# A change to a kernel

A Trainium2 kernel in Tile. Each change is traced through the code before it is run; then its result is given, and at the end why.

## The inputs

From the reference program:

~~~python
kernel_name = 'mk_perceiver_d1_seqx_r2_7e8c6c'
~~~

The reference program's inputs, by name, type and shape:

~~~text
x: float32 [4, 128, 1024]
ctx_2048: float32 [4, 2048, 1024]
L0_xattn_Wq: float32 [1024, 1024]
L0_xattn_bq: float32 [1024]
L0_xattn_Wkv: float32 [1024, 2048]
L0_xattn_bkv: float32 [2048]
L0_xattn_Wp: float32 [1024, 1024]
L0_xattn_bp: float32 [1024]
L0_attn_Wq: float32 [1024, 1024]
L0_attn_bq: float32 [1024]
L0_attn_Wk: float32 [1024, 1024]
L0_attn_bk: float32 [1024]
L0_attn_Wv: float32 [1024, 1024]
L0_attn_bv: float32 [1024]
L0_attn_Wo: float32 [1024, 1024]
L0_attn_bo: float32 [1024]
L0_ffn_gate_up_packed: int32 [5632, 128]
L0_ffn_gate_up_scales: float16 [8, 5632]
L0_ffn_down_packed: int32 [1024, 352]
L0_ffn_down_scales: float16 [22, 1024]
~~~

## The kernel

This version passes the check below. Parts that the changes do not touch are left out, as marked.

~~~python
import math
from contextlib import ExitStack
import numpy as np
import concourse.bass as bass
import concourse.tile as tile
from concourse import bass_isa, mybir
from concourse._compat import with_exitstack
from concourse.bass import ts
from concourse.masks import make_causal_mask, make_identity
F32 = mybir.dt.float32
BF16 = mybir.dt.bfloat16
F16 = mybir.dt.float16
I32 = mybir.dt.int32
I16 = mybir.dt.int16
F32R = mybir.dt.float32r
AF = mybir.ActivationFunctionType
ALU = mybir.AluOpType
AX = mybir.AxisListType
PSUM = bass.MemoryType.PSUM
DRAM = bass.MemoryType.DRAM
P = 128
B, S, C = 4, 128, 1024
NT = B * S // P
NC = C // P
H, D = 16, 64
NP = H // 2
NK = 4 * 2048
KB = NK // 512
KT = NK // P
KC = 2048
NKC = NK // KC
SC = 1024
NSC = NK // SC
NEC = 2
EC = NK // NEC
LAG_T = NSC + 4
LAG_V = NSC + 7
COPIES_DVE = (0, 4)
INNER = 2816
WORDS = INNER // 8
NI = INNER // P
WHOLE = 2
REST = (NI - 8 * WHOLE) // 2
ROUND = 12582912.0
LOWEST = -3.0e38
F16_UNITS = 16777216.0
UP = 4096.0
# ... lines 48 to 50 left out
def tile_perceiver(
    ctx: ExitStack,
    tc: tile.TileContext,
    x,
    ctxT,
    xWq,
    xbq,
    xWkv,
    xbkv,
    xWp,
    xbp,
# ... lines 62 to 76 left out
):
    nc = tc.nc
    const = ctx.enter_context(tc.tile_pool(name="const", bufs=1))
    dram = ctx.enter_context(tc.tile_pool(name="dram", bufs=1, space=DRAM))
    ident = const.tile([P, P], F32, name="ident")
    make_identity(nc, ident)
    k_d = [dram.tile([H, 2, D, KC // 2], BF16, name=f"k_d{c}") for c in range(NKC)]
    sk_d = [dram.tile([H, KC], F32, name=f"sk_d{c}") for c in range(NKC)]
    v_d = dram.tile([NK, C], F32, name="v_d")
    sv_d = dram.tile([1, C], F32, name="sv_d")
    vq_d = dram.tile([NP, P, KT, P], F16, name="vq_d")
    gu_d = dram.tile([2 * NI, P, NC, P], F32, name="gu_d")
    dn_d = dram.tile([2, NI // 2, P, 2, 512], F32, name="dn_d")
    def load_row(pool, row, n, name):
        t = pool.tile([P, n], F32, name=name)
        nc.sync.dma_start(out=t, in_=row.partition_broadcast(P))
        return t
    def transpose_into(psum, dst, src, columns, scale=1.0):
        for g in range(2):
            pt = psum.tile([P, 4, P], F32, name="pt", tag="pt", bufs=2)
            for i in range(4):
                nc.tensor.transpose(pt[:, i, :], columns(src, 4 * g + i), ident)
            nc.scalar.mul(dst[:, 4 * g : 4 * g + 4, :], pt, scale)
    def chunk(src, k):
        return src[:, ts(k, P)]
    def layernorm(pool, xt, xn):
        st = pool.tile([P, 2, nc.vector.BN_STATS_DIM], F32, name="ln_st", tag="ln_st", bufs=2)
        for i in range(2):
            nc.vector.bn_stats(st[:, i, :], xt[:, ts(i, 512)])
        mv = pool.tile([P, 2], F32, name="ln_mv", tag="ln_mv", bufs=2)
        nc.vector.bn_aggr(mv, st)
        rstd = pool.tile([P, 1], F32, name="ln_rstd", tag="ln_rstd", bufs=2)
        nc.vector.tensor_scalar_add(rstd, mv[:, 1:2], 1e-5)
        nc.scalar.activation(rstd, rstd, AF.Sqrt)
        nc.vector.reciprocal(rstd, rstd)
        nc.vector.tensor_scalar(xn, xt, mv[:, 0:1], rstd, ALU.subtract, ALU.mult)
    def matmul_chunks(ps, lhs, rhs):
        for k in range(NC):
            nc.tensor.matmul(ps, lhsT=lhs(k), rhs=rhs(k), start=(k == 0), stop=(k == NC - 1))
    def split(src, hi, lo, df):
        split_hi(src, hi)
        split_lo(src, hi, lo, df)
    def split_hi(src, hi):
        nc.scalar.mul(hi, src, 1.0 - 0.5 / UP)
    def split_lo(src, hi, lo, df):
        nc.vector.tensor_tensor(lo, src, hi, ALU.subtract)
        nc.vector.scalar_tensor_tensor(df, lo, -1.0 - UP, src, ALU.mult, ALU.add)
    def matmul_halves(a, b, lhs, rhs):
        for k in range(NC):
            for i, ps in enumerate((a, a, b)):
                nc.tensor.matmul(
                    ps,
                    lhsT=lhs(i, k),
                    rhs=rhs(i, k),
                    start=(k == 0 and i != 1),
                    stop=(k == NC - 1 and i != 0),
                )
    def heads(t):
        return t.rearrange("p (h d) -> p h d", d=D)
    def quantise(pool, val, n, s_out, out_b, pre=1.0):
        am = pool.tile([P, n], F32, name="am", tag="am", bufs=2)
        nc.vector.tensor_reduce(am, heads(val), AX.X, ALU.max, apply_absolute_value=True)
        if pre != 1.0:
            nc.vector.tensor_scalar_mul(am, am, pre)
        nc.vector.tensor_scalar(s_out, am, 1.0 / 127.0, 1e-8, ALU.mult, ALU.max)
        rs = pool.tile([P, n], F32, name="rs", tag="rs", bufs=2)
        nc.vector.reciprocal(rs, s_out)
        if pre != 1.0:
            nc.vector.tensor_scalar_mul(rs, rs, pre)
        sc = pool.tile([P, n * D], F32, name="qsc", tag="qsc", bufs=1)
        nc.vector.tensor_tensor(
            heads(sc), heads(val), rs.unsqueeze(2).to_broadcast([P, n, D]), ALU.mult
        )
        nc.vector.tensor_scalar(out_b, sc, ROUND, ROUND, ALU.add, ALU.subtract)
    xq = ExitStack()
    qpool = xq.enter_context(tc.tile_pool(name="qpool", bufs=1, side="right"))
    qT = qpool.tile([P, H, NT * P], BF16, name="qT")
    sq = qpool.tile([P, NT, H], F32, name="sq")
    nsq = qpool.tile([P, NT, H], F32, name="nsq")
    kvstack = ExitStack()
    kv_w = kvstack.enter_context(tc.tile_pool(name="kv_w", bufs=1))
    ident_b = kv_w.tile([P, P], BF16, name="ident_b")
    make_identity(nc, ident_b)
    sk = kv_w.tile([P, NKC, H, KC // P], F32, name="sk")
    vmax = kv_w.tile([P, C], F32, name="vmax", tag="vmax")
    nc.vector.memset(vmax, 0.0)
    w_src = xWkv.rearrange("(k p) n -> p k n", p=P)
    def load_halves(i):
        w3 = []
        for k in range(NC):
            raw = kv_w.tile([P, C], F32, name="w_raw", tag="w_raw", bufs=2)
            nc.sync.dma_start(out=raw, in_=w_src[:, k, ts(i, C)])
            parts = [
                kv_w.tile([P, C], F32R, name=f"w_{n}", tag=f"w_{n}", bufs=NC) for n in "hld"
            ]
            split(raw, *parts)
            nc.scalar.mul(parts[1], parts[1], UP)
            w3.append(parts)
        bias = kv_w.tile([P, C], F32, name="bkv", tag="bkv")
        nc.sync.dma_start(out=bias, in_=xbkv[ts(i, C)].partition_broadcast(P))
        return w3, bias
    with tc.tile_pool(name="q_w", bufs=1) as q_w, tc.tile_pool(
        name="q_ps", bufs=2, space=PSUM
    ) as q_ps:
        xts = []
        for t in range(NT):
            xt = q_w.tile([P, C], F32, name=f"xt{t}", tag="xt", bufs=2)
            nc.sync.dma_start(out=xt, in_=x[ts(t, P), :])
            xts.append(xt)
        wq_src = xWq.rearrange("(k p) n -> p k n", p=P)
        wqs = {}
        for n in range(2):
            for k in range(NC):
                wqs[n, k] = q_w.tile([P, 512], F32, name=f"wq{n}_{k}", tag="wq", bufs=NC + 1)
                nc.sync.dma_start(out=wqs[n, k], in_=wq_src[:, k, ts(n, 512)])
        bq = load_row(q_w, xbq, C, "bq")
        halves = load_halves(1)
        xnTs = []
        for t in range(NT):
            xn = q_w.tile([P, C], F32, name=f"xn{t}", tag="xn", bufs=1)
            layernorm(q_w, xts[t], xn)
            xnT = q_w.tile([P, NC, P], F32, name=f"xnT{t}")
            transpose_into(q_ps, xnT, xn, chunk)
            xnTs.append(xnT)
        for n in range(2):
            for t in range(NT):
                ps = q_ps.tile([P, 512], F32, name="q_ps_t", tag="ps")
                matmul_chunks(ps, lambda k: xnTs[t][:, k, :], lambda k: wqs[n, k])
                qf = q_w.tile([P, 512], F32, name="qf", tag="qf", bufs=2)
                nc.vector.tensor_tensor(qf, ps, bq[:, ts(n, 512)], ALU.add)
                qi = q_w.tile([P, 512], BF16, name="qi", tag="qi", bufs=2)
                quantise(q_w, qf, 8, sq[:, t, ts(n, 8)], qi, pre=1.0 / math.sqrt(D))
                pt = q_ps.tile([P, 4, P], BF16, name="q_pt", tag="ptb")
                for p in range(4):
                    nc.tensor.transpose(pt[:, p, :], qi[:, ts(p, P)], ident_b)
                for j in range(2):
                    rows = slice(D * j, D * j + D)
                    nc.scalar.copy(qT[rows, 8 * n + j : 8 * n + 8 : 2, ts(t, P)], pt[rows])
        nc.vector.tensor_scalar_mul(nsq, sq, -1.0)
        nc.scalar.dma_start(out=qT[D:P, 0:H:2, :], in_=qT[0:D, 0:H:2, :])
        nc.scalar.dma_start(out=qT[0:D, 1:H:2, :], in_=qT[D:P, 1:H:2, :])
    kv_c = kvstack.enter_context(tc.tile_pool(name="kv_c", bufs=2))
    kv_t = kvstack.enter_context(tc.tile_pool(name="kv_t", bufs=2))
    kv_ps = kvstack.enter_context(tc.tile_pool(name="kv_ps", bufs=6, space=PSUM))
    tokens = {}
    def load_tokens(s):
        if s < 2 * KT:
            raw = kv_c.tile([P, NC, P], F32, name="c_raw", tag="c_raw")
            nc.sync.dma_start(out=raw, in_=ctxT[s % KT])
            c3 = [kv_c.tile([P, NC, P], F32R, name=f"c_{n}", tag=f"c_{n}") for n in "hld"]
            split(raw, *c3)
            tokens[s] = c3
    def project_tile(s, halves):
        w3, bias = halves
        load_tokens(s + 1)
        c3 = tokens.pop(s)
        f = kv_t.tile([P, C], F32, name="f", tag="f", bufs=2)
        for n in range(2):
            cols = ts(n, 512)
            a = kv_ps.tile([P, 512], F32, name="kv_a", tag="ps")
            b = kv_ps.tile([P, 512], F32, name="kv_b", tag="ps")
            matmul_halves(a, b, lambda i, k: c3[i][:, k, :], lambda i, k: w3[k][i][:, cols])
            fa = kv_t.tile([P, 512], F32, name="fa", tag="fa")
            nc.scalar.mul(fa, a, 1.0 + 1.0 / UP)
            nc.vector.scalar_tensor_tensor(f[:, cols], b, -1.0 / UP, fa, ALU.mult, ALU.add)
        nc.vector.tensor_tensor(f, f, bias, ALU.add)
        return f
    shifts = kv_w.tile([P, 2], I32, name="shifts")
    nc.sync.dma_start(out=shifts, in_=nibbles)
    def load_words(src, rows, cols, g_src, g0):
        words = kv_t.tile([P, 512], I32, name="words", tag="ki")
        scales = kv_t.tile([P, 512], F16, name="scales", tag="scales")
        n = rows.stop - rows.start
        for at in range(0, P, n):
            nc.sync.dma_start(out=words[at : at + n, :], in_=src[rows, cols])
        for g in range(8):
            nc.sync.dma_start(
                out=scales[ts(g, 16), :],
                in_=g_src[g0 + g % (n // 16), cols].partition_broadcast(16),
            )
        return words, scales
    def expand(words, scales, by, n, dst):
        bits = kv_t.tile([P, C], I32, name="bits", tag="vl")
        b3 = bits.rearrange("p (i n) -> p i n", n=n)
        for i, shift in enumerate(by):
            nc.vector.tensor_scalar(
                b3[:, i, :], words, shift, 3, ALU.logical_shift_left, ALU.arith_shift_right
            )
        nc.vector.tensor_scalar(bits, bits, FP4_BITS, None, ALU.bitwise_and)
        w = kv_w.tile([P, C], F32, name="w_ffn", tag="w_raw", bufs=2)
        nc.vector.tensor_tensor(
            w.rearrange("p (i n) -> p i n", n=n),
            b3.bitcast(F16).rearrange("p i (n two) -> p i n two", two=2)[:, :, :, 1],
            scales.unsqueeze(1).to_broadcast([P, len(by), n]),
            ALU.mult,
        )
        nc.gpsimd.dma_start(out=dst, in_=w.rearrange("p (i n) -> p i n", n=n))
    def ffn_weights():
        for u in range(2 * NI):
            if u % 4 == 0:
                words, scales = load_words(gu_packed, slice(0, P), ts(u // 4, 512), gu_scales, 0)
            cols = ts(u % 4, P)
            by = [28 - 4 * i for i in range(8)]
            yield expand(words[:, cols], scales[:, cols], by, P, gu_d[u])
        for n in range(2):
            cols = ts(n, 512)
            for i in range(WHOLE):
                words, scales = load_words(dn_packed, slice(P * i, P * i + P), cols, dn_scales, 8 * i)
                for k in range(0, 8, 2):
                    by = [28 - 4 * k, 24 - 4 * k]
                    yield expand(words, scales, by, 512, dn_d[n, 4 * i + k // 2])
            for q in range(REST):
                w0 = P * WHOLE + 32 * q
                words, scales = load_words(
                    dn_packed, slice(w0, w0 + 32), cols, dn_scales, 8 * WHOLE + 2 * q
                )
                by = [shifts[:, i : i + 1] for i in range(2)]
                yield expand(words, scales, by, 512, dn_d[n, 4 * WHOLE + q])
    load_tokens(0)
    steps = ffn_weights()
    for tt in range(KT):
        f = project_tile(tt, halves)
        for _ in range(2 if tt in (KT // 3, 2 * KT // 3) else 1):
            next(steps, None)
        va = kv_t.tile([P, C], F32, name="va", tag="qsc", bufs=1)
        nc.scalar.activation(va, f, AF.Abs)
        nc.vector.tensor_tensor(vmax, vmax, va, ALU.max)
        nc.gpsimd.dma_start(out=v_d[ts(tt, P), :], in_=f)
    halves = load_halves(0)
    vall = kv_t.tile([P, C], F32, name="vall", tag="qsc", bufs=1)
    nc.gpsimd.partition_all_reduce(vall, vmax, P, bass_isa.ReduceOp.max)
    nc.vector.tensor_scalar(vall, vall, 1.0 / 127.0, 1e-8, ALU.mult, ALU.max)
    rsv = kv_w.tile([P, C], F32, name="rsv", tag="vmax")
    nc.vector.reciprocal(rsv, vall)
    nc.gpsimd.dma_start(out=sv_d, in_=vall[0:1, :])
    vls = {}
    def load_v(tt):
        if tt < KT:
            vls[tt] = kv_t.tile([P, C], F32, name="vl", tag="vl", bufs=2)
            nc.gpsimd.dma_start(out=vls[tt], in_=v_d[ts(tt, P), :])
    def quantise_v(tt):
        if tt % 2 == 0:
            vls["q"] = kv_t.tile([P, NP, 2, P], F16, name="vq", tag="vq", bufs=1)
        vl, vq = vls.pop(tt), vls["q"]
        nc.vector.tensor_tensor(vl, vl, rsv, ALU.mult)
        nc.vector.tensor_scalar(
            vq[:, :, tt % 2, :],
            vl.rearrange("n (p d) -> n p d", d=P),
            ROUND,
            ROUND,
            ALU.add,
            ALU.subtract,
        )
        load_v(tt + 2)
        if tt % 2 == 1:
            nc.gpsimd.dma_start(
                out=vq_d[:, :, tt - 1 : tt + 1, :].rearrange("p n i d -> n p (i d)"),
                in_=vq.rearrange("n p i d -> n p (i d)"),
            )
    def key_scales(c):
        row = kv_t.tile([P, P, 2], F32, name="sk_row", tag="sk_row", bufs=1)
        for e in range(2):
            pt = kv_ps.tile([P, P], F32, name="sk_pt", tag="ps")
            nc.tensor.transpose(
                pt, sk[:, c].rearrange("p h (i e) -> p e h i", e=2)[:, e], ident
            )
            nc.scalar.copy(row[:, :, e], pt)
        nc.gpsimd.dma_start(
            out=sk_d[c].rearrange("h (i n) -> (h i) n", n=2 * P), in_=row.rearrange("p n e -> p (n e)")
        )
    load_v(0)
    load_v(1)
    for tt in range(KT):
        f = project_tile(KT + tt, halves)
        if tt % 2 == 0:
            kst = kv_t.tile([P, NP, 256], BF16, name="kst", tag="kst", bufs=1)
        ki = kv_t.tile([P, C], BF16, name="ki", tag="ki")
        tiles = KC // P
        c, at_tile = divmod(tt, tiles)
        quantise(kv_t, f, H, sk[:, c, :, at_tile], ki)
        pt = kv_ps.tile([P, NP, P], BF16, name="kv_pt", tag="ptb", bufs=2)
        for p in range(NP):
            nc.tensor.transpose(pt[:, p, :], ki[:, ts(p, P)], ident_b)
        nc.scalar.copy(kst.rearrange("p h (n e) -> p h n e", e=2)[:, :, :, tt % 2], pt)
        quantise_v(tt)
        if tt % 2 == 1:
            group, block = divmod(at_tile // 2, SC // 256)
            half, at_block = divmod(block, SC // 512)
            at_key = 512 * group + 256 * at_block
            for j in range(2):
                nc.gpsimd.dma_start(
                    out=k_d[c][j:H:2, half, :, at_key : at_key + 256].rearrange("p d n -> d p n"),
                    in_=kst[D * j : D * j + D],
                )
        if at_tile == 2 and c > 0:
            key_scales(c - 1)
    key_scales(NKC - 1)
    kvstack.close()
    opool_s = ExitStack()
    opool = opool_s.enter_context(tc.tile_pool(name="opool", bufs=1))
    xo = [opool.tile([P, NT, 512], F32, name=f"xo{n}", tag=f"x{n}") for n in range(2)]
    both = opool.tile([P, 2, C], F32, name="sv_bp", tag="x2")
    sv, bp = both[:, 0, :], both[:, 1, :]
    nc.sync.dma_start(out=sv, in_=sv_d[0].partition_broadcast(P))
    nc.sync.dma_start(out=bp, in_=xbp.partition_broadcast(P))
    with tc.tile_pool(name="at", bufs=2) as at, tc.tile_pool(
        name="at_s", bufs=4
    ) as small, tc.tile_pool(name="sc_ps", bufs=2, space=PSUM) as sc_ps, tc.tile_pool(
        name="at_ps", bufs=3, space=PSUM
    ) as at_ps:
        kts, vqs, sks = {}, {}, {}
        def load_keys(h, c):
            kt = at.tile([P, KC // 2], BF16, name=f"kt{h}_{c}", tag="kt", bufs=5)
            nc.sync.dma_start(out=kt, in_=k_d[c][h].rearrange("f d n -> (f d) n"))
            kts[h, c] = kt
        def load_values(p):
            vq = at.tile([P, KT, P], F16, name=f"vq{p}", tag="vq")
            for c in range(NKC):
                part = ts(c, KT // NKC)
                nc.gpsimd.dma_start(out=vq[:, part, :], in_=vq_d[p, :, part, :])
            vqs[p] = vq
        def load_scales(h, g):
            t = at.tile([P, SC], F32, name=f"sk{h}_{g}", tag="sk", bufs=9)
            c, half = divmod(g, 2)
            nc.sync.dma_start(out=t, in_=sk_d[c][h, ts(half, SC)].partition_broadcast(P))
            sks[h, g] = t
        units = [(h, t) for h in range(H) for t in range(NT)]
        state, avs, sums = {}, {}, {}
        def scores(n, g):
            h, t = units[n]
            if g == 0:
                mx = small.tile([P, NSC], F32, name="mx", tag="mx")
                state[n] = {"mx": mx, "e": [], "a": []}
            if g % (NSC // NEC) == 0:
                e = at.tile([P, EC], F32, name="e", tag="e", bufs=3)
                state[n]["e"].append(e)
            ps = sc_ps.tile([P, SC], F32, name="sc", tag="sc")
# ... lines 414 to 432 left out
        def maximum(n):
            h, t = units[n]
            st = state[n]
            m = st["m"] = small.tile([P, 1], F32, name="m", tag="m")
            nc.vector.tensor_reduce(m, st["mx"], AX.X, ALU.max)
            nc.vector.tensor_scalar(
                m, m, nsq[:, t, h : h + 1], math.log(255.0), ALU.mult, ALU.add
            )
            if t == 0:
                sums[h] = small.tile([P, NT, NEC], F32, name="sum", tag="sum")
        def exponentials(n, c):
            h, t = units[n]
            st = state[n]
            a = at.tile([P, EC], I16, name="a", tag="a", bufs=3)
# ... lines 447 to 455 left out
        def transposes(n, g):
            a = state[n]["a"][g // (NSC // NEC)].bitcast(F32)
            at_word = SC // 2 * (g % (NSC // NEC))
            pt = at_ps.tile([P, SC // 256, P], F32, name="a_pt", tag="a_pt")
            for i in range(SC // 256):
                nc.tensor.transpose(
                    pt[:, i, :], a[:, at_word + P * i : at_word + P * i + P], ident
                )
            aT = at.tile([P, SC // 256, P], I32, name="aT", tag="aT", bufs=6)
            copy = nc.vector.tensor_copy if g in COPIES_DVE else nc.scalar.copy
            copy(aT, pt.bitcast(I32))
            state[n]["aT", g] = aT
        def values(n, g):
            h, t = units[n]
            p, j = divmod(h, 2)
            if t == 0 and g == 0:
                avs[h] = at_ps.tile([P, NT, D], F32, name="av", tag="av", bufs=1)
# ... lines 473 to 485 left out
            if t == NT - 1:
                r = small.tile([P, NT], F32, name="r", tag="r")
# ... lines 488 to 507 left out
        def at_step(s):
            return divmod(s, NSC) if 0 <= s < n_steps else None
# ... lines 510 to 531 left out
    xpool = ctx.enter_context(tc.tile_pool(name="xpool", bufs=1, side="right"))
    x1 = xpool.tile([P, NT, C], F32, name="x1")
    sa_s = ExitStack()
    x3_s = ExitStack()
    x3pool = x3_s.enter_context(tc.tile_pool(name="x3pool", bufs=1, side="right"))
    x3 = [x3pool.tile([P, NT, NC, P], F32R, name=f"x3_{c}") for c in "hld"]
    sa = sa_s.enter_context(tc.tile_pool(name="sa", bufs=1))
    sa_d = sa_s.enter_context(tc.tile_pool(name="sa_d", bufs=6))
    sa_f = sa_s.enter_context(tc.tile_pool(name="sa_f", bufs=1))
    sa_w = sa_s.enter_context(tc.tile_pool(name="sa_w", bufs=6))
    sa_ps = sa_s.enter_context(tc.tile_pool(name="sa_ps", bufs=2, space=PSUM))
    agenda = []
    def do(step, fn, *args):
        agenda.append((step, len(agenda), fn, args))
    PARTS = [(xWp, 0), (xWp, 1), (aWv, 0), (aWq, 0), (aWk, 0), (aWq, 1), (aWk, 1), (aWv, 1)]
    PARTS += [(aWo, 0), (aWo, 1)]
    GROUP = NC
    PART = NT * GROUP
# ... lines 550 to 554 left out
    def load_first(k):
        tag = "qT" if k < 4 else ("kT" if k < 6 else "aT")
        w = sa_f.tile([P, 512], F32, name=f"wp0_{k}", tag=tag, bufs=4 if k < 4 else 2)
        nc.sync.dma_start(out=w, in_=w_src2[0][:, k, :])
        w_first[k] = w
    def load_x(t):
        nc.sync.dma_start(out=x1[:, t, :], in_=x[ts(t, P), :])
    def load_bias(b, n):
        row = sa.tile([P, 512], F32, name="row", tag="row", bufs=3)
        nc.sync.dma_start(out=row, in_=b[ts(n, 512)].partition_broadcast(P))
        return row
    def load_pair(h, kp):
        raw = sa_f.tile([P, 2, 512], F32, name="w_raw", tag="w_raw", bufs=2)
        nc.sync.dma_start(out=raw, in_=w_src2[h][:, 2 * kp : 2 * kp + 2, :])
        live["raw", h, kp] = raw
    def split_pair_hi(h, kp):
        w3s[h, kp] = [
            pool.tile([P, 2, 512], F32R, name=f"sw_{c}", tag=f"sw_{c}")
            for pool, c in ((sa_w, "h"), (sa_w, "l"), (sa_d, "d"))
        ]
        split_hi(live["raw", h, kp], w3s[h, kp][0])
    def split_pair(h, kp):
        split_lo(live.pop(("raw", h, kp)), *w3s[h, kp])
    def add_row(t, n, row):
        nc.gpsimd.tensor_tensor(x1[:, t, ts(n, 512)], x1[:, t, ts(n, 512)], row, ALU.add)
    def first_transposes(t):
        xoT = sa.tile([P, NC, P], F32, name="xoT", tag="sc", bufs=3)
        for g in range(2):
            pt = sa_ps.tile([P, 4, P], F32, name="pt", tag="pt", bufs=3)
            for i in range(4):
                nc.tensor.transpose(pt[:, i, :], xo[g][:, t, ts(i, P)], ident)
            nc.scalar.copy(xoT[:, ts(g, 4), :], pt)
        live["xoT", t] = xoT
    def first_split(t):
        hi, lo, df = (x[:, t] for x in x3)
        split(live["xoT", t], hi, lo, df)
        nc.scalar.mul(lo, lo, UP)
    def split_transposes(t, g, chunks):
        pt = sa_ps.tile([P, 4, P], F32, name="pt", tag="pt", bufs=3)
        for i, c in enumerate(chunks):
            nc.tensor.transpose(pt[:, i, :], c, ident)
        hi, lo, df = (x[:, t, ts(g, 4), :] for x in x3)
        split(pt, hi, lo, df)
        nc.scalar.mul(lo, lo, UP)
    def first_step(t, k):
        if k == 0:
            acc[0, t] = sa_ps.tile([P, 512], F32, name="acc_a", tag="a")
        nc.tensor.matmul(
            acc[0, t],
            lhsT=live["xoT", t][:, k, :],
            rhs=w_first[k],
            start=(k == 0),
            stop=(k == NC - 1),
        )
    def product_step(h, t, k):
        if k == 0:
            acc[h, t] = [
                sa_ps.tile([P, 512], F32, name=f"acc_{c}", tag=c) for c in "ab"
            ]
        w3 = w3s[h, k // 2]
        a, b = acc[h, t]
        for i, ps in enumerate((a, a, b)):
# ... lines 617 to 622 left out
            )
    def join(h, t, plus, dst):
        a, b = acc.pop((h, t))
        nc.vector.scalar_tensor_tensor(dst, a, 1.0 + 1.0 / UP, plus, ALU.mult, ALU.add)
        nc.vector.scalar_tensor_tensor(dst, b, -1.0 / UP, dst, ALU.mult, ALU.add)
    def join_residual(h, t, n):
        o = x1[:, t, ts(n, 512)]
        if h == 0:
            nc.vector.tensor_tensor(o, acc.pop((0, t)), o, ALU.add)
        else:
            join(h, t, o, o)
    def stats(t, n):
        if n == 0:
            live["st", t] = sa.tile(
                [P, 2, nc.vector.BN_STATS_DIM], F32, name="ln_st", tag="ln_st", bufs=NT
            )
        nc.vector.bn_stats(live["st", t][:, n, :], x1[:, t, ts(n, 512)])
    def normalise(t, up=1.0):
        mv = sa.tile([P, 2], F32, name="ln_mv", tag="ln_mv", bufs=2)
        nc.vector.bn_aggr(mv, live.pop(("st", t)))
        rstd = sa.tile([P, 1], F32, name="ln_rstd", tag="ln_rstd", bufs=2)
        nc.vector.tensor_scalar(rstd, mv[:, 1:2], 1e-5, up**-2, ALU.add, ALU.mult)
        nc.scalar.activation(rstd, rstd, AF.Sqrt)
        nc.vector.reciprocal(rstd, rstd)
        xn = live["xn", t] = sa.tile([P, C], F32, name="xn", tag="sc", bufs=3)
        nc.vector.tensor_scalar(
            xn, x1[:, t, :], mv[:, 0:1], rstd, ALU.subtract, ALU.mult
        )
    def xn_transposes(t, g, words=False):
        xn = live["xn", t]
        if words:
            cols = [xn.rearrange("p (w n) -> p w n", n=8)[:, :, 4 * g + i] for i in range(4)]
        else:
            cols = [xn[:, ts(4 * g + i, P)] for i in range(4)]
        split_transposes(t, g, cols)
    def join_values(h, t, n, row):
        join(h, t, row[0], vs[n][:, t, :])
    def join_rotary(h, t, row):
        f = live["f", h, t] = sa.tile([P, 512], F32, name="f", tag="f", bufs=1)
        join(h, t, row[0], f)
        rot = sa.tile([P, 512], F32, name="rot", tag="rot", bufs=1)
# ... lines 664 to 677 left out
    def rotary_transposes(h, t, tag, bufs):
        f = live.pop(("f", h, t))
        pt = sa_ps.tile([P, 4, P], F32, name="pt", tag="pt", bufs=3)
        for i in range(4):
            nc.tensor.transpose(pt[:, i, :], f[:, ts(i, P)], ident)
        fT = live[tag, t] = sa_f.tile([P, 4, P], F32, name=tag, tag=tag, bufs=bufs)
        nc.scalar.copy(fT, pt)
    def causal_scores(t, n):
        sc = live["sc", t, n] = sa.tile([P, 8, P], F32, name="sa_sc", tag="sc", bufs=3)
        pss = [sa_ps.tile([P, 4, P], F32, name="sa_scp", tag="pt", bufs=3) for _ in range(2)]
# ... lines 688 to 698 left out
        mx = live["mx", t, n] = sa.tile([P, 8], F32, name="sa_mx", tag="sa_mx", bufs=2)
        nc.vector.tensor_reduce(mx, sc, AX.X, ALU.max)
        nc.vector.tensor_scalar_mul(mx, mx, -1.0 / math.sqrt(D))
    def causal_exponentials(t, n):
        sc, mx = live["sc", t, n], live.pop(("mx", t, n))
        sm = live["sm", t, n] = sa.tile([P, 8], F32, name="sa_sm", tag="sa_sm", bufs=NT)
        for h in range(8):
            nc.scalar.activation(
                sc[:, h, :],
                sc[:, h, :],
                AF.Exp,
                bias=mx[:, h : h + 1],
                scale=1.0 / math.sqrt(D),
                accum_out=sm[:, h : h + 1],
            )
    def causal_transposes(t, n, q):
        sc = live["sc", t, n]
        pt = sa_ps.tile([P, 4, P], F32, name="pt", tag="pt", bufs=3)
        for i in range(4):
            nc.tensor.transpose(pt[:, i, :], sc[:, 4 * q + i, :], ident)
        aT = live["aT", t, n, q] = sa_f.tile([P, 4, P], F32, name="sa_aT", tag="aT", bufs=2)
        nc.scalar.copy(aT, pt)
    def causal_values(t, n, q):
        if q == 0:
            live["po", t, n] = sa_ps.tile([P, 8, D], F32, name="sa_po", tag="po", bufs=1)
# ... lines 724 to 738 left out
    def ao_transposes(t, g):
        split_transposes(t, g, [aos[g][:, t, ts(i, P)] for i in range(4)])
    vs, aos = {}, {}
    def half_tile(which, name, n, tag):
        which[n] = opool.tile([P, NT, 512], F32, name=f"{name}{n}", tag=tag)
    cs = sa.tile([P, 2, D], F32, name="cs")
    mask = sa.tile([P, P], BF16, name="mask")
    rows = {}
    def keep(key, fn, *args):
        rows[key] = fn(*args)
    with tc.manual_schedule():
# ... lines 750 to 823 left out
        for step, _, fn, args in sorted(agenda, key=lambda a: a[:2]):
# ... lines 825 to 827 left out
    with tc.tile_pool(name="ff_t", bufs=2) as ff_t, tc.tile_pool(name="ff", bufs=1) as ff:
        hT = [ff.tile([P, 512], F32, name=f"hT{j}", tag=f"hT{j}") for j in range(NI)]
        ss = ff.tile([P, NT, 2], F32, name="ss")
        def load_ffn(src, n):
            raw = ff_t.tile([P, C], F32, name="fw_raw", tag="fw_raw")
            nc.sync.dma_start(out=raw.rearrange("p (i n) -> p i n", n=n), in_=src)
            parts = [ff_t.tile([P, C], F32R, name=f"fw_{c}", tag=f"fw_{c}") for c in "hld"]
            split(raw, *parts)
            return [t.rearrange("p (i n) -> p i n", n=n) for t in parts]
        def joined(pool, a, b, name):
            fa = ff_t.tile([P, 512], F32, name="fa", tag="fa")
            nc.scalar.mul(fa, a, 1.0 + 1.0 / UP)
            t = pool.tile([P, 512], F32, name=name, tag=name)
            nc.vector.scalar_tensor_tensor(t, b, -1.0 / UP, fa, ALU.mult, ALU.add)
            return t
        with tc.tile_pool(name="ff_g", bufs=2) as ff_g, tc.tile_pool(
            name="gu_ps", bufs=2, space=PSUM
        ) as gu_ps:
            for j in range(NI):
                gu = []
                for i, name in enumerate(("gate", "up")):
                    w3 = load_ffn(gu_d[2 * j + i], P)
                    a, b = (
                        gu_ps.tile([P, 512], F32, name=f"{name}_{c}", tag=f"{name}_{c}")
# ... lines 852 to 857 left out
                sg = ff_g.tile([P, 512], F32, name="sg", tag="sg")
# ... lines 859 to 862 left out
        with tc.tile_pool(name="ff_h", bufs=1) as ff_h, tc.tile_pool(
            name="y_ps", bufs=1, space=PSUM
        ) as y_ps:
            h3 = [[ff_h.tile([P, 512], F32R, name=f"h3_{c}{j}") for c in "hl"] for j in range(NI)]
            y = ff_h.tile([P, NT, C], F32, name="y")
            for n in range(2):
                yab = [
                    [y_ps.tile([P, 512], F32, name=f"y{t}_{c}", tag=f"y{t}_{c}") for c in "ab"]
                    for t in range(NT)
                ]
                for j in range(NI):
                    if n == 0:
# ... lines 875 to 878 left out
                        df = ff.tile([P, 512], F32R, name=f"h3_d{j}", tag=f"hT{j}")
# ... lines 880 to 892 left out
                for t in range(NT):
                    yt = joined(ff_h, *yab[t], "yt")
                    nc.scalar.mul(y[:, t, ts(n, 512)], yt, FP4_UP)
                    sqr = ff_h.tile([P, 512], F32, name="sqr", tag="sqr")
# ... lines 897 to 899 left out
            ms = ff.tile([P, NT], F32, name="ms")
# ... lines 901 to 909 left out
def _rope_table():
    pos = np.arange(S, dtype=np.float32)[:, None]
    exps = -np.arange(0, D, 2, dtype=np.float32) / np.float32(D)
    thetas = np.repeat(np.power(np.float32(10000.0), exps), 2)
    angles = pos * thetas[None, :]
    sin = np.sin(angles)
    sin[:, 0::2] = -sin[:, 0::2]
    return np.stack([np.cos(angles), sin]).astype(np.float32)
# ... lines 918 to 930 left out
def _by_chunk(a):
    a = a.reshape(2, INNER, a.shape[-1])[:, _inner_order()]
    return a.reshape(2, NI, P, -1).transpose(1, 0, 2, 3).reshape(2 * INNER, -1).T
def _nibbles():
    s = np.arange(P, dtype=np.int32)[:, None] // 32
    return 28 - 4 * np.concatenate([s, s + 4], axis=1)
def kernel(**inputs):
# ... lines 938 to 954 left out
    args = [
        nc.dram_tensor(k, v.shape, mybir.dt.from_np(v.dtype), kind="ExternalInput").ap()
        for k, v in arrays.items()
    ]
    args.append(nc.dram_tensor("out", (B * S, C), F32, kind="ExternalOutput").ap())
# ... lines 960 to 964 left out
~~~

## The check

Each version is built for the chip and then run in the instruction-level simulator with its race detector on. The run must end, and the outputs must be finite and agree with the reference within bounds. A version can fail by a data race, a semaphore race, a deadlock, NaN or inf, wrong values, a read of memory that it has not written, or a refusal by the build. The simulator fills memory that was never written with NaN and refuses most reads of bytes that still belong to an earlier tile. Tile gives a tile its slot at its first write; tiles of one tag take their slots in the order in which the code first writes them, while other ready work may be reordered; a deadlock over slots is found when the kernel is built. The race detector takes semaphore waits and drains, with what follows from them, as order. Queue order serves between TensorE's matmuls and transposes, except in the row-tile case below; on another engine it does not order a compute instruction's write after an earlier compute instruction's read, whatever the distance. It also counts as data races, when nothing orders them, two engines on one PSUM bank and 32-partition quadrant, reads included; two matmuls from different row tiles of one tiling mode into one bank and quadrant; and two Pool instructions in which different Q7 cores both read or both write the same 16 partitions, the cores being counted from each operand's start partition. A wait on an engine's compute instruction covers its earlier compute instructions. Most reads of SBUF or PSUM bytes last written under another tensor's name are refused, padding included.

## Change 1, to the kernel above

~~~diff
--- before.py
+++ after.py
@@ -38,10 +38,12 @@
 COPIES_DVE = (0, 4)
 INNER = 2816
 WORDS = INNER // 8
+V_AUTO = KT - 4
+TILE = 2 * NC
+V_QUANT = (5, 54)
 NI = INNER // P
 WHOLE = 2
 REST = (NI - 8 * WHOLE) // 2
-ROUND = 12582912.0
 LOWEST = -3.0e38
 F16_UNITS = 16777216.0
 UP = 4096.0
@@ -143,11 +145,9 @@
         nc.vector.reciprocal(rs, s_out)
         if pre != 1.0:
             nc.vector.tensor_scalar_mul(rs, rs, pre)
-        sc = pool.tile([P, n * D], F32, name="qsc", tag="qsc", bufs=1)
         nc.vector.tensor_tensor(
-            heads(sc), heads(val), rs.unsqueeze(2).to_broadcast([P, n, D]), ALU.mult
+            heads(out_b), heads(val), rs.unsqueeze(2).to_broadcast([P, n, D]), ALU.mult
         )
-        nc.vector.tensor_scalar(out_b, sc, ROUND, ROUND, ALU.add, ALU.subtract)
     xq = ExitStack()
     qpool = xq.enter_context(tc.tile_pool(name="qpool", bufs=1, side="right"))
     qT = qpool.tile([P, H, NT * P], BF16, name="qT")
@@ -157,24 +157,19 @@
     kv_w = kvstack.enter_context(tc.tile_pool(name="kv_w", bufs=1))
     ident_b = kv_w.tile([P, P], BF16, name="ident_b")
     make_identity(nc, ident_b)
-    sk = kv_w.tile([P, NKC, H, KC // P], F32, name="sk")
     vmax = kv_w.tile([P, C], F32, name="vmax", tag="vmax")
     nc.vector.memset(vmax, 0.0)
     w_src = xWkv.rearrange("(k p) n -> p k n", p=P)
-    def load_halves(i):
-        w3 = []
-        for k in range(NC):
-            raw = kv_w.tile([P, C], F32, name="w_raw", tag="w_raw", bufs=2)
-            nc.sync.dma_start(out=raw, in_=w_src[:, k, ts(i, C)])
-            parts = [
-                kv_w.tile([P, C], F32R, name=f"w_{n}", tag=f"w_{n}", bufs=NC) for n in "hld"
-            ]
-            split(raw, *parts)
-            nc.scalar.mul(parts[1], parts[1], UP)
-            w3.append(parts)
-        bias = kv_w.tile([P, C], F32, name="bkv", tag="bkv")
-        nc.sync.dma_start(out=bias, in_=xbkv[ts(i, C)].partition_broadcast(P))
-        return w3, bias
+    def load_chunk(i, k, pool=kv_w, tag="w_raw"):
+        raw = pool.tile([P, C], F32, name="w_raw", tag=tag, bufs=2)
+        nc.sync.dma_start(out=raw, in_=w_src[:, k, ts(i, C)])
+        return raw
+    def halves_of_chunk():
+        return [kv_w.tile([P, C], F32R, name=f"w_{n}", tag=f"w_{n}", bufs=NC) for n in "hld"]
+    def kv_bias(i, n):
+        row = kv_w.tile([P, 512], F32, name="bkv", tag="bkv", bufs=3)
+        nc.sync.dma_start(out=row, in_=xbkv[ts(2 * i + n, 512)].partition_broadcast(P))
+        bias[i].append(row)
     with tc.tile_pool(name="q_w", bufs=1) as q_w, tc.tile_pool(
         name="q_ps", bufs=2, space=PSUM
     ) as q_ps:
@@ -190,7 +185,15 @@
                 wqs[n, k] = q_w.tile([P, 512], F32, name=f"wq{n}_{k}", tag="wq", bufs=NC + 1)
                 nc.sync.dma_start(out=wqs[n, k], in_=wq_src[:, k, ts(n, 512)])
         bq = load_row(q_w, xbq, C, "bq")
-        halves = load_halves(1)
+        w3 = {0: [], 1: []}
+        bias = {0: [], 1: []}
+        for k in range(NC):
+            raw = load_chunk(1, k)
+            w3[1].append(halves_of_chunk())
+            split(raw, *w3[1][k])
+            nc.scalar.mul(w3[1][k][1], w3[1][k][1], UP)
+        for n in range(2):
+            kv_bias(1, n)
         xnTs = []
         for t in range(NT):
             xn = q_w.tile([P, C], F32, name=f"xn{t}", tag="xn", bufs=1)
@@ -204,8 +207,10 @@
                 matmul_chunks(ps, lambda k: xnTs[t][:, k, :], lambda k: wqs[n, k])
                 qf = q_w.tile([P, 512], F32, name="qf", tag="qf", bufs=2)
                 nc.vector.tensor_tensor(qf, ps, bq[:, ts(n, 512)], ALU.add)
+                qn = q_w.tile([P, 512], I16, name="qn", tag="qn", bufs=2)
+                quantise(q_w, qf, 8, sq[:, t, ts(n, 8)], qn, pre=1.0 / math.sqrt(D))
                 qi = q_w.tile([P, 512], BF16, name="qi", tag="qi", bufs=2)
-                quantise(q_w, qf, 8, sq[:, t, ts(n, 8)], qi, pre=1.0 / math.sqrt(D))
+                nc.scalar.copy(qi, qn)
                 pt = q_ps.tile([P, 4, P], BF16, name="q_pt", tag="ptb")
                 for p in range(4):
                     nc.tensor.transpose(pt[:, p, :], qi[:, ts(p, P)], ident_b)
@@ -215,37 +220,52 @@
         nc.vector.tensor_scalar_mul(nsq, sq, -1.0)
         nc.scalar.dma_start(out=qT[D:P, 0:H:2, :], in_=qT[0:D, 0:H:2, :])
         nc.scalar.dma_start(out=qT[0:D, 1:H:2, :], in_=qT[D:P, 1:H:2, :])
-    kv_c = kvstack.enter_context(tc.tile_pool(name="kv_c", bufs=2))
+    kv_c = kvstack.enter_context(tc.tile_pool(name="kv_c", bufs=3))
     kv_t = kvstack.enter_context(tc.tile_pool(name="kv_t", bufs=2))
-    kv_ps = kvstack.enter_context(tc.tile_pool(name="kv_ps", bufs=6, space=PSUM))
-    tokens = {}
+    kv_only = ExitStack()
+    kv_v = kv_only.enter_context(tc.tile_pool(name="kv_v", bufs=2))
+    kv_ps = kvstack.enter_context(tc.tile_pool(name="kv_ps", bufs=8, space=PSUM))
+    raws, tokens, accs, fs = {}, {}, {}, {}
     def load_tokens(s):
         if s < 2 * KT:
-            raw = kv_c.tile([P, NC, P], F32, name="c_raw", tag="c_raw")
-            nc.sync.dma_start(out=raw, in_=ctxT[s % KT])
-            c3 = [kv_c.tile([P, NC, P], F32R, name=f"c_{n}", tag=f"c_{n}") for n in "hld"]
-            split(raw, *c3)
-            tokens[s] = c3
-    def project_tile(s, halves):
-        w3, bias = halves
-        load_tokens(s + 1)
-        c3 = tokens.pop(s)
-        f = kv_t.tile([P, C], F32, name="f", tag="f", bufs=2)
-        for n in range(2):
-            cols = ts(n, 512)
-            a = kv_ps.tile([P, 512], F32, name="kv_a", tag="ps")
-            b = kv_ps.tile([P, 512], F32, name="kv_b", tag="ps")
-            matmul_halves(a, b, lambda i, k: c3[i][:, k, :], lambda i, k: w3[k][i][:, cols])
-            fa = kv_t.tile([P, 512], F32, name="fa", tag="fa")
-            nc.scalar.mul(fa, a, 1.0 + 1.0 / UP)
-            nc.vector.scalar_tensor_tensor(f[:, cols], b, -1.0 / UP, fa, ALU.mult, ALU.add)
-        nc.vector.tensor_tensor(f, f, bias, ALU.add)
-        return f
+            raws[s] = kv_c.tile([P, NC, P], F32, name="c_raw", tag="c_raw", bufs=2)
+            nc.sync.dma_start(out=raws[s], in_=ctxT[s % KT])
+    def tokens_hi(s):
+        tokens[s] = [kv_c.tile([P, NC, P], F32R, name=f"c_{n}", tag=f"c_{n}") for n in "hld"]
+        split_hi(raws[s], tokens[s][0])
+    def tokens_lo(s):
+        split_lo(raws.pop(s), *tokens[s])
+    def project(s, n, k):
+        if k == 0:
+            accs[s, n] = [kv_ps.tile([P, 512], F32, name=f"kv_{c}", tag="ps") for c in "ab"]
+        a, b = accs[s, n]
+        for i, ps in enumerate((a, a, b)):
+            nc.tensor.matmul(
+                ps,
+                lhsT=tokens[s][i][:, k, :],
+                rhs=w3[s < KT][k][i][:, ts(n, 512)],
+                start=(k == 0 and i != 1),
+                stop=(k == NC - 1 and i != 0),
+            )
+    def join(s, n):
+        if n == 0:
+            fs[s] = kv_t.tile([P, C], F32, name="f", tag="f")
+        f = fs[s][:, ts(n, 512)]
+        a, b = accs.pop((s, n))
+        nc.vector.scalar_tensor_tensor(f, a, 1.0 + 1.0 / UP, bias[s < KT][n], ALU.mult, ALU.add)
+        nc.vector.scalar_tensor_tensor(f, b, -1.0 / UP, f, ALU.mult, ALU.add)
+    vas = {}
+    def keep_v(s):
+        nc.gpsimd.dma_start(out=v_d[ts(s, P), :], in_=fs[s])
+        vas[s] = kv_v.tile([P, C], F32, name="va", tag="va", bufs=1)
+        nc.scalar.activation(vas[s], fs.pop(s), AF.Abs)
+    def max_v(s):
+        nc.vector.tensor_tensor(vmax, vmax, vas.pop(s), ALU.max)
     shifts = kv_w.tile([P, 2], I32, name="shifts")
     nc.sync.dma_start(out=shifts, in_=nibbles)
     def load_words(src, rows, cols, g_src, g0):
-        words = kv_t.tile([P, 512], I32, name="words", tag="ki")
-        scales = kv_t.tile([P, 512], F16, name="scales", tag="scales")
+        words = kv_v.tile([P, 512], I32, name="words", tag="words")
+        scales = kv_v.tile([P, 512], F16, name="scales", tag="scales")
         n = rows.stop - rows.start
         for at in range(0, P, n):
             nc.sync.dma_start(out=words[at : at + n, :], in_=src[rows, cols])
@@ -256,7 +276,7 @@
             )
         return words, scales
     def expand(words, scales, by, n, dst):
-        bits = kv_t.tile([P, C], I32, name="bits", tag="vl")
+        bits = kv_v.tile([P, C], I32, name="bits", tag="bits")
         b3 = bits.rearrange("p (i n) -> p i n", n=n)
         for i, shift in enumerate(by):
             nc.vector.tensor_scalar(
@@ -293,84 +313,183 @@
                 by = [shifts[:, i : i + 1] for i in range(2)]
                 yield expand(words, scales, by, 512, dn_d[n, 4 * WHOLE + q])
     load_tokens(0)
+    tokens_hi(0)
+    tokens_lo(0)
     steps = ffn_weights()
-    for tt in range(KT):
-        f = project_tile(tt, halves)
-        for _ in range(2 if tt in (KT // 3, 2 * KT // 3) else 1):
+    for u in range(V_AUTO):
+        load_tokens(u + 1)
+        tokens_hi(u + 1)
+        tokens_lo(u + 1)
+        for n in range(2):
+            for k in range(NC):
+                project(u, n, k)
+            join(u, n)
+        for _ in range(2 if u % 8 == 7 else 1):
             next(steps, None)
-        va = kv_t.tile([P, C], F32, name="va", tag="qsc", bufs=1)
-        nc.scalar.activation(va, f, AF.Abs)
-        nc.vector.tensor_tensor(vmax, vmax, va, ALU.max)
-        nc.gpsimd.dma_start(out=v_d[ts(tt, P), :], in_=f)
-    halves = load_halves(0)
-    vall = kv_t.tile([P, C], F32, name="vall", tag="qsc", bufs=1)
-    nc.gpsimd.partition_all_reduce(vall, vmax, P, bass_isa.ReduceOp.max)
-    nc.vector.tensor_scalar(vall, vall, 1.0 / 127.0, 1e-8, ALU.mult, ALU.max)
-    rsv = kv_w.tile([P, C], F32, name="rsv", tag="vmax")
-    nc.vector.reciprocal(rsv, vall)
-    nc.gpsimd.dma_start(out=sv_d, in_=vall[0:1, :])
-    vls = {}
-    def load_v(tt):
-        if tt < KT:
-            vls[tt] = kv_t.tile([P, C], F32, name="vl", tag="vl", bufs=2)
-            nc.gpsimd.dma_start(out=vls[tt], in_=v_d[ts(tt, P), :])
-    def quantise_v(tt):
-        if tt % 2 == 0:
-            vls["q"] = kv_t.tile([P, NP, 2, P], F16, name="vq", tag="vq", bufs=1)
-        vl, vq = vls.pop(tt), vls["q"]
-        nc.vector.tensor_tensor(vl, vl, rsv, ALU.mult)
-        nc.vector.tensor_scalar(
-            vq[:, :, tt % 2, :],
-            vl.rearrange("n (p d) -> n p d", d=P),
-            ROUND,
-            ROUND,
-            ALU.add,
-            ALU.subtract,
+        keep_v(u)
+        max_v(u)
+    vls, vis, vqs = {}, {}, {}
+    kis, kTs, ksts, sks = {}, {}, {}, {}
+    kv = {}
+    def weight_raw(k):
+        raws["w", k] = load_chunk(0, k, *((kv_v, "bits") if k % 2 else (kv_w, "w_raw")))
+    def weight_hi(k):
+        w3[0].append(halves_of_chunk())
+        split_hi(raws["w", k], w3[0][k][0])
+    def weight_lo(k):
+        split_lo(raws.pop(("w", k)), *w3[0][k])
+    def weight_up(k):
+        nc.scalar.mul(w3[0][k][1], w3[0][k][1], UP)
+    def next_pass():
+        kv_only.close()
+        kv["t"] = kv_only.enter_context(tc.tile_pool(name="kv_k", bufs=2))
+    def scales_of_v():
+        vall = kv_t.tile([P, C], F32, name="vall", tag="f")
+        nc.gpsimd.partition_all_reduce(vall, vmax, P, bass_isa.ReduceOp.max)
+        kv["vall"] = vall
+    def inverse_scales_of_v():
+        vall = kv["vall"]
+        nc.vector.tensor_scalar(vall, vall, 1.0 / 127.0, 1e-8, ALU.mult, ALU.max)
+        kv["rsv"] = kv_w.tile([P, C], F32, name="rsv", tag="vmax")
+        nc.vector.reciprocal(kv["rsv"], vall)
+        nc.gpsimd.dma_start(out=sv_d, in_=vall[0:1, :])
+    def load_v(v):
+        if v < KT:
+            vls[v] = kv_w.tile([P, C], F32, name="vl", tag="w_raw", bufs=2)
+            nc.gpsimd.dma_start(out=vls[v], in_=v_d[ts(v, P), :])
+    def quantise_v(v):
+        vis[v] = kv["t"].tile([P, C], I16, name="vi", tag="vi", bufs=1)
+        nc.vector.tensor_tensor(vis[v], vls.pop(v), kv["rsv"], ALU.mult)
+        load_v(v + 2)
+    def store_v(v):
+        if v % 2 == 0:
+            vqs["q"] = kv["t"].tile([P, NP, 2, P], F16, name="vq", tag="vq", bufs=1)
+        vq = vqs["q"]
+        nc.scalar.copy(vq[:, :, v % 2, :], vis.pop(v).rearrange("n (p d) -> n p d", d=P))
+        if v % 2 == 1:
+            nc.gpsimd.dma_start(
+                out=vq_d[:, :, v - 1 : v + 1, :].rearrange("p n i d -> n p (i d)"),
+                in_=vq.rearrange("n p i d -> n p (i d)"),
+            )
+    def quantise_k(u, n):
+        c, at_tile = divmod(u, KC // P)
+        if n == 0:
+            kis[u] = kv["t"].tile([P, C], I16, name="ki", tag="ki")
+            if at_tile == 0:
+                sks[c] = kv_t.tile([P, H, KC // P], F32, name="sk", tag="sk")
+        f = fs[KT + u][:, ts(n, 512)]
+        quantise(kv_t, f, H // 2, sks[c][:, ts(n, H // 2), at_tile], kis[u][:, ts(n, 512)])
+    def transpose_k(u, n):
+        kT = kTs[u, n] = kv["t"].tile([P, NP // 2, P], F16, name="kT", tag="kT", bufs=3)
+        nc.sync.dma_start_transpose(out=kT, in_=kis[u][:, ts(n, 512)].bitcast(F16))
+    def store_k(u, n):
+        if u % 2 == 0:
+            ksts[n] = kv["t"].tile([P, NP // 2, 256], BF16, name="kst", tag=f"kst{n}", bufs=1)
+        kst = ksts[n]
+        nc.scalar.copy(
+            kst.rearrange("p h (n e) -> p h n e", e=2)[:, :, :, u % 2], kTs.pop((u, n)).bitcast(I16)
         )
-        load_v(tt + 2)
-        if tt % 2 == 1:
-            nc.gpsimd.dma_start(
-                out=vq_d[:, :, tt - 1 : tt + 1, :].rearrange("p n i d -> n p (i d)"),
-                in_=vq.rearrange("n p i d -> n p (i d)"),
-            )
+        if u % 2 == 1:
+            c, at_tile = divmod(u, KC // P)
+            group, block = divmod(at_tile // 2, SC // 256)
+            half, at_block = divmod(block, SC // 512)
+            at_key = 512 * group + 256 * at_block
+            hs = H // 2 * n
+            for j in range(2):
+                nc.gpsimd.dma_start(
+                    out=k_d[c][
+                        hs + j : hs + H // 2 : 2, half, :, at_key : at_key + 256
+                    ].rearrange("p d n -> d p n"),
+                    in_=kst[D * j : D * j + D],
+                )
     def key_scales(c):
-        row = kv_t.tile([P, P, 2], F32, name="sk_row", tag="sk_row", bufs=1)
+        row = kv["t"].tile([P, P, 2], F32, name="sk_row", tag="sk_row", bufs=1)
         for e in range(2):
             pt = kv_ps.tile([P, P], F32, name="sk_pt", tag="ps")
-            nc.tensor.transpose(
-                pt, sk[:, c].rearrange("p h (i e) -> p e h i", e=2)[:, e], ident
-            )
+            nc.tensor.transpose(pt, sks[c].rearrange("p h (i e) -> p e h i", e=2)[:, e], ident)
             nc.scalar.copy(row[:, :, e], pt)
         nc.gpsimd.dma_start(
             out=sk_d[c].rearrange("h (i n) -> (h i) n", n=2 * P), in_=row.rearrange("p n e -> p (n e)")
         )
-    load_v(0)
-    load_v(1)
-    for tt in range(KT):
-        f = project_tile(KT + tt, halves)
-        if tt % 2 == 0:
-            kst = kv_t.tile([P, NP, 256], BF16, name="kst", tag="kst", bufs=1)
-        ki = kv_t.tile([P, C], BF16, name="ki", tag="ki")
-        tiles = KC // P
-        c, at_tile = divmod(tt, tiles)
-        quantise(kv_t, f, H, sk[:, c, :, at_tile], ki)
-        pt = kv_ps.tile([P, NP, P], BF16, name="kv_pt", tag="ptb", bufs=2)
-        for p in range(NP):
-            nc.tensor.transpose(pt[:, p, :], ki[:, ts(p, P)], ident_b)
-        nc.scalar.copy(kst.rearrange("p h (n e) -> p h n e", e=2)[:, :, :, tt % 2], pt)
-        quantise_v(tt)
-        if tt % 2 == 1:
-            group, block = divmod(at_tile // 2, SC // 256)
-            half, at_block = divmod(block, SC // 512)
-            at_key = 512 * group + 256 * at_block
-            for j in range(2):
-                nc.gpsimd.dma_start(
-                    out=k_d[c][j:H:2, half, :, at_key : at_key + 256].rearrange("p d n -> d p n"),
-                    in_=kst[D * j : D * j + D],
-                )
-        if at_tile == 2 and c > 0:
-            key_scales(c - 1)
-    key_scales(NKC - 1)
+    agenda = []
+    def do(step, fn, *args):
+        agenda.append((step, len(agenda), fn, args))
+    for s in range(V_AUTO, 2 * KT):
+        at = TILE * s
+        if KT - 2 <= s < KT:
+            for k in range(NC):
+                for n in range(2):
+                    do(TILE * (KT - 2) + 4 * k + 2 * (s - KT + 2) + n, project, s, n, k)
+        else:
+            for n in range(2):
+                for k in range(NC):
+                    do(at + NC * n + k, project, s, n, k)
+    at = TILE * V_AUTO
+    do(at - 1, load_tokens, V_AUTO + 1)
+    do(at, load_tokens, V_AUTO + 2)
+    for s, hi, lo in ((V_AUTO + 1, 0.1, 1), (V_AUTO + 2, 2, 4), (V_AUTO + 3, 16.1, 18.2), (KT, 32.3, 34.2)):
+        do(at + hi, tokens_hi, s)
+        do(at + lo, tokens_lo, s)
+        do(at + lo + 1, load_tokens, s + 2)
+    for s in range(V_AUTO, KT - 2):
+        e = TILE * (s + 1)
+        do(e - 7.8, join, s, 0)
+        do(e + 0.2, join, s, 1)
+        do(e + 2.2, keep_v, s)
+        do(e + (4.5 if s < KT - 3 else 17.5), max_v, s)
+    at = TILE * (KT - 2)
+    for k in range(NC):
+        do(at + (k if k < 4 else 4 * k - 10), weight_raw, k)
+        do(at + 4 * k + 4.1, weight_hi, k)
+        do(at + 4 * k + 5.7, weight_lo, k)
+        do(at + (9.6, 13.4, 17.6, 22.8, 26.6, 30.4, 35, 38.6)[k], weight_up, k)
+    at = TILE * KT
+    do(at - 20, kv_bias, 0, 0)
+    do(at - 2.8, join, KT - 2, 0)
+    do(at + 6.6, join, KT - 2, 1)
+    for n in range(2):
+        do(at + 6.7, join, KT - 1, n)
+    do(at + 6.8, kv_bias, 0, 1)
+    do(at + 9, keep_v, KT - 2)
+    do(at + 15.5, max_v, KT - 2)
+    do(at + 16.5, keep_v, KT - 1)
+    do(at + 20, max_v, KT - 1)
+    do(at + 20.5, next_pass)
+    for u in range(KT):
+        at = TILE * (KT + u)
+        s = KT + u
+        if u + 1 < KT:
+            do(at + (6.5 if u == 0 else 0.1), tokens_hi, s + 1)
+            do(at + (7.5 if u == 0 else 2.2), tokens_lo, s + 1)
+        do(at + (8 if u == 0 else 3), load_tokens, s + 3)
+        do(at + (12.4 if u == 0 else 9.6), join, s, 0)
+        do(at + (21.5 if u == 0 else 11.6), quantise_k, u, 0)
+        do(at + TILE + 0.2, join, s, 1)
+        do(at + TILE + (2.2 if u + 1 == KT else 5.6), quantise_k, u, 1)
+        do(at + (22 if u == 0 else 14.2), transpose_k, u, 0)
+        do(at + TILE + (4.6 if u + 1 == KT else 8.2), transpose_k, u, 1)
+        do(at + TILE + (11 if u == 0 else 4), store_k, u, 0)
+        do(at + TILE + (9 if u + 1 == KT else 13), store_k, u, 1)
+        if u % (KC // P) == KC // P - 1:
+            do(at + TILE + (5 if u + 1 == KT else 9.5), key_scales, u // (KC // P))
+    at = TILE * (KT + 2)
+    do(at, scales_of_v)
+    do(at + TILE + 14.5, inverse_scales_of_v)
+    for v in range(2):
+        do(at + TILE + v, load_v, v)
+    first, last = V_QUANT
+    done = 0
+    for u in range(first, last):
+        at = TILE * (KT + u)
+        upto = -(-KT * (u + 1 - first) // (last - first))
+        for i, v in enumerate(range(done, upto)):
+            do(at + 8 + 6 * i, quantise_v, v)
+            do(at + 10 + 6.2 * i, store_v, v)
+        done = upto
+    with tc.manual_schedule():
+        for step, _, fn, args in sorted(agenda, key=lambda a: a[:2]):
+            fn(*args)
+    kv_only.close()
     kvstack.close()
     opool_s = ExitStack()
     opool = opool_s.enter_context(tc.tile_pool(name="opool", bufs=1))
~~~

### Trace

1. The hunks in order.
 - Constants: `V_AUTO = KT - 4` (60), `TILE = 16`, `V_QUANT = (5, 54)`; `ROUND` goes.
 - `quantise`: no `qsc` scratch; one multiply writes `out_b`.
 - kv setup: `sk` leaves `kv_w`; `load_halves` becomes `load_chunk`, `halves_of_chunk`, `kv_bias` (tag `bkv`, 3 slots).
 - q part: an I16 `qn`, then `nc.scalar.copy(qi, qn)`.
 - Pools: `kv_c` gets 3 slots, `kv_v` is new and later replaced by `kv_k`, and `kv_ps` has 8 banks under `ps`.
 - V pass: 60 automatic trips, then an agenda under `tc.manual_schedule()`.
 - K pass: I16 `ki`, a DMA transpose into `kT`, a ScalarE copy into `kst0`/`kst1`; V is quantised through `vi`.

2. Rounding. `nc.vector.tensor_tensor(heads(out_b), ...)` now writes I16, so the output conversion rounds. Truncation would damage the values. The Trainium skill does not say which rounding the conversion uses. The passing kernel writes an I16 tile `a` in `exponentials`, but its line is left out. Magnitudes stay near 127, so range is safe and I16 to BF16 or F16 is exact. A small doubt remains.

3. FFN steps. `2 * NI` is 44; each `n` adds 8 + 3, so the total is 66. The loop makes 60 `next` calls plus one extra for u = 7, 15, ..., 55, seven in all: 67. Every tile of `gu_d` and `dn_d` is written.

4. Token slots, with base b = 16*60. `c_h`, `c_l`, `c_d` have 3 slots. Tokens 60, 61, 62 fill them; `tokens_hi(63)` at b+16.1 follows the last project of 60 at b+15. `tokens_hi(64)` at b+32.3 follows 61's last at b+31. `tokens_hi(65)` at 16*64+6.5 follows 62's last interleaved project at b+61. A middle K trip, u = 20, writes 85 into the slot of 82, finished earlier.
 `c_raw` has 2 slots: 63 loads at b+2 after `tokens_lo(61)` at b+1, 64 at b+5 after b+4, 65 at b+19.2 after b+18.2, 66 at b+35.2 after b+34.2. `load_tokens(s + 3)` stops at `2 * KT`, and each `tokens_hi` has a loaded raw. This closes.

5. Weights, base c = 16*62. Do the new halves overwrite old ones in use? Chunk k of V is last read at c+4k+3, and `weight_hi` is at c+4k+4.1. Raw slots alternate: k = 4 loads at c+6 after `weight_lo(0)` at 5.7; k = 5 at 10 after 9.7; k = 6 at 14 after 13.7; k = 7 at 18 after 17.7. `weight_up(7)` at 38.6 precedes project k = 7 of tile 64 at c+39, and follows `weight_lo(7)` at 33.7. `w3[s < KT]` and `bias[s < KT]` index with True and False, which match keys 1 and 0.

6. PSUM. Tiles 62 and 63 open eight accumulators at c, c+1, c+2, c+3. The last pair of 61 leaves at `join(61, 1)`, c+0.2, before the fourth pair at c+3. With d = 16*64, tile 64 n = 0 needs a pair at d, and `join(62, 0)` is at d-2.8. Its n = 1 at d+8 follows joins at 6.6 and 6.7. `key_scales` at step 9.5 finds four banks taken and uses two more. Each accumulator has its own bank, and each join reads one PSUM operand, as the Trainium skill's PSUM page requires of VectorE.

7. Bias slots. `kv_bias(0, 0)` takes the third at d-20; `kv_bias(0, 1)` at d+6.8 takes that of `bias[1][0]`, last read by `join(63, 0)` at d+6.7. Its reader `join(64, 1)` comes at d+16.2.

8. Tag `f`, two slots, shared with `vall`. Can it deadlock? `f` 64 starts at d+12.4 after `keep_v(62)` at d+9; 65 at d+25.6 after `keep_v(63)` at 16.5. `vall` at d+32 takes 64's slot, free after d+21.6. `f` 66 at d+41.6 takes 65's, free at 37.6. `f` 67 at d+57.6 meets `vall` still alive until `inverse_scales_of_v` at d+62.5; the other slot, of 66, is free after `quantise_k(2, 1)` at d+53.6. A strict rotation would stop here, but slots come from a free pool, so 67 takes the free one. `f` 68 at d+73.6 has both choices settled. This closes on the free pool.

9. Pool change. `next_pass` is at d+20.5; the last users of `kv_v` are `weight_lo(7)` at d+1.7 and `max_v(63)` at d+20. The first `kv["t"]` use is `quantise_k(0, 0)` at d+21.5. `kv_v` is the topmost SBUF pool on its side (`kv_ps` is PSUM), so closing keeps stack order. `va` has one slot: keep at d+9, max 15.5, keep 16.5, max 20.

10. Space, KiB per partition: `kv_w` about 114.3, `kv_c` 44, `kv_t` about 10.2, `kv_v` 18 (`kv_k` also 18), `qpool` and const about 4.7: some 191, below 208.

11. The K path. Within trip u: `quantise_k` 11.6, `transpose_k` 14.2, `store_k` at 20; second half 21.6, 24.2, 29. First trip: 21.5/21.6, 22/24.2, 27/29. Last trip: second half 18.2, 20.6, 25. Each read follows its write. `ki` has 2 slots and is fully transposed before u+2. `kst{n}` receives both parities before its DMA; heads `hs + j : hs + 8 : 2` give 4, matching `[64, 4, 256]`. `sks[c]` has 16 columns and both halves before `key_scales`.

12. The DMA transpose. It is on SP, 2-byte, SBUF destination, 128 partitions, offsets 0 and 1024 bytes. The Trainium skill's DMA page demands HWDGE, a 2-byte dtype, multiples of 16 and 32-byte alignment: all met. All transposes share one stream, so the corruption between two streams does not arise. Does the F16 view matter? An int16 -1 is 0xFFFF, an fp16 NaN pattern. A transpose moves bytes, and `kTs.pop((u, n)).bitcast(I16)` reads integers. A finiteness test on the DMA's F16 view would trip; nothing printed shows one. The 3-D `out` order (column within block on partitions) matches the old `pt[:, p, :]`, if the builder takes blocks so.

13. The V path. `scales_of_v` at d+32 follows the last max. `rsv` takes the `vmax` slot after the reduce. Loads of v 0 and 1 reuse `w_raw`, idle by then. From u = 5, `upto` is 2, 3, 4, ...; u = 53 gives 64. `vi` has one slot: quantise 8, store 10, quantise 14, store 16.2, next trip 24. `vq` is stored on odd v only.

14. Forecast. All slot, order and space counts close. The riskiest access is the F16 view of negative integers in `dma_start_transpose`, closed by the later `bitcast(I16)` provided nothing inspects the view; after it come conversion rounding and the late `vall`. The likeliest result is a pass, with E the main alternative.

Verdict before the run: it passes the check (chance of passing: 72 in 100).

### Result

The version produced NaN or inf.

~~~text
NonfiniteError: ki_6143 has 32363 nan elements, 49.38201904296875%
~~~

## Trying a fix

Step 12 found it. `ki_6143` is `ki`, and 32363 of the 128 x 512 = 65536 elements in one half are negative integers seen as fp16 NaNs. The repair supplies real F16 values in the same bytes before `transpose_k`; `store_k` must then read `kT` as F16.

~~~diff
--- before.py
+++ after.py
@@ -379,5 +379,7 @@
                 sks[c] = kv_t.tile([P, H, KC // P], F32, name="sk", tag="sk")
         f = fs[KT + u][:, ts(n, 512)]
-        quantise(kv_t, f, H // 2, sks[c][:, ts(n, H // 2), at_tile], kis[u][:, ts(n, 512)])
+        ki = kis[u][:, ts(n, 512)]
+        quantise(kv_t, f, H // 2, sks[c][:, ts(n, H // 2), at_tile], ki)
+        nc.vector.tensor_copy(ki.bitcast(F16), ki)
     def transpose_k(u, n):
         kT = kTs[u, n] = kv["t"].tile([P, NP // 2, P], F16, name="kT", tag="kT", bufs=3)
@@ -388,5 +390,5 @@
         kst = ksts[n]
         nc.scalar.copy(
-            kst.rearrange("p h (n e) -> p h n e", e=2)[:, :, :, u % 2], kTs.pop((u, n)).bitcast(I16)
+            kst.rearrange("p h (n e) -> p h n e", e=2)[:, :, :, u % 2], kTs.pop((u, n))
         )
         if u % 2 == 1:
~~~

Integers up to about 127 in magnitude are exact in F16 and BF16, so the DMA sees only finite numbers and `kst` receives the same keys. The copy runs in place over identical 2-byte elements, so no slot or space total changes. Rounding still happens in the I16 write. The remaining risks lie behind the first fault: the block order of the transpose and the conversion's rounding. A pass is likelier than not. Chance of passing: 77 in 100.

The patched version passed the check.

The run confirms that the F16 view of signed integers was what the check refused, and also passes the block order, the rounding and the late `vall`; the patched version was not run on a chip. The patch only quiets the check: the transpose moved the integers' bytes unchanged before, and the later `bitcast(I16)` read them back, so `kst` should receive the same keys either way. `ki` now holds true F16 values when `transpose_k` reads it, and `kT` is read in the dtype it carries. The DMA transpose stays, at the price of one more VectorE copy per half tile.

## Why change 1 failed

The simulator tests a DMA's source for finiteness in the dtype it is accessed as, although the DMA only moves bytes. As fp16, every value from -127 to -1 (0xFF81 to 0xFFFF) has an exponent of all ones and a nonzero mantissa. Before the change `ki` was BF16 and held real values, transposed on TensorE. On a chip the transpose reorders on the write side without a cast, so only the checker should object.

The trace in hindsight. Step 12 went wrong. It worked out the NaN pattern and that a finiteness test would trip, then set it aside with "nothing printed shows one"; step 14 still named this access as the riskiest. The check names "NaN or inf" among its failures without limiting them to the outputs, and so left room for such a test. The later `bitcast(I16)` on `kT` could not help the source operand.

Step 10 also miscounted: `NT` is 4, so `qT` takes 16 KiB and `qpool` with `ident` about 17, not 4.7. The total is about 203.5 KiB, still below 208 but close. Step 2's rounding doubt and step 8's late `vall` concern lines that the patched version keeps, so neither fails this check.

To carry over. When integer data is bitcast to a float dtype just to be moved, work out which float patterns its values form: small negative int16 values are fp16 NaNs, and this check inspects the DMA's source in the viewed dtype.
